# A change to a kernel

A Trainium2 kernel in raw Bass. Each change is traced through the code before it is run; then its result is given, and at the end why.

## The inputs

The reference program's inputs, by name, type and shape:

~~~text
r_item_emb_d128: float32 [2048, 128]
r_item_id: int32 [2048]
r_likes_level: int32 [2048]
r_views_level: int32 [2048]
r_item_seq: int32 [2048, 50]
L0_rec_item_table: float32 [91718, 128]
L0_rec_cate_table: float32 [11, 128]
L0_rec_mm_w: float32 [128, 128]
L0_rec_mm_b: float32 [128]
L0_rec_mm_ln_g: float32 [128]
L0_rec_mm_ln_b: float32 [128]
L0_rec_aw1: float32 [512, 64]
L0_rec_ab1: float32 [64]
L0_rec_aw2: float32 [64, 1]
L0_rec_ab2: float32 [1]
L0_rec_se_w1: float32 [5, 2]
L0_rec_se_b1: float32 [2]
L0_rec_se_w2: float32 [2, 5]
L0_rec_se_b2: float32 [5]
L0_rec_bil_W: float32 [4, 128, 128]
L0_rec_cross_K: float32 [2, 1920, 1920]
L0_rec_cross_bias: float32 [2, 1920]
L0_rec_w1: float32 [1920, 512]
L0_rec_b1: float32 [512]
L0_rec_ln1g: float32 [512]
L0_rec_ln1b: float32 [512]
L0_rec_w2: float32 [512, 256]
L0_rec_b2: float32 [256]
L0_rec_ln2g: float32 [256]
L0_rec_ln2b: float32 [256]
L0_rec_w3: float32 [256, 1]
L0_rec_b3: float32 [1]
~~~

## The kernel

This version passes the check below. Parts that the changes do not touch are left out, as marked.

~~~python
from contextlib import ExitStack
import concourse.bass as bass
from concourse import mybir
ALU = mybir.AluOpType
ACT = mybir.ActivationFunctionType
AX = mybir.AxisListType
F32 = mybir.dt.float32
F32R = mybir.dt.float32r
I32 = mybir.dt.int32
P = 128
EMB = 128
SEQ = 50
HID = 64
FIELDS = 5
FEATS = FIELDS + FIELDS * (FIELDS - 1) // 2
TILES = (2, 4, 4, 4, 2)
CHUNKS = len(TILES)
BASE = tuple(sum(TILES[:c]) for c in range(CHUNKS))
TPC = max(TILES)
NB = TPC * P
GRP = 10
SUB = 5
NG = SEQ // GRP
KG = 5
UNITS = FEATS // KG
H1 = 512
H2 = 256
RING = 3
SBUFS = 3
BANKS = 3
EPS = 1e-5
WEIGH_SPLIT = 4
LEAST = -3.0e38
MASKED = -1.0e9
DMA = 16
ROWS = {}
# ... lines 37 to 42 left out
NROWS = _at
IMG_ROWS = ROWS["ab1"][0]
COLS = {}
_at = 0
for _name, _n in (("g1", 4), ("lb1", 4), ("g2", 2), ("lb2", 2), ("w3", 2), ("cb", 2 * FEATS), ("ab1t", 1), ("aw2h", 2)):
    COLS[_name] = (_at, _at + _n)
    _at += _n
NCOLS = _at
BLOCKS = 2 * FEATS * UNITS
STREAM = BLOCKS + FEATS
STEPS = 2 * FEATS
GROUP_STEPS = {
    4: [[1 + 6 * j + g for g in range(NG)] for j in range(4)],
    2: [[1 + 12 * j + 2 * g for g in range(NG)] for j in range(2)],
}
class Step:
    def __init__(self, chunk, k):
        self.chunk, self.k = chunk, k
        self.layer, self.n = (None, None) if chunk is None else divmod(k, FEATS)
        self.grp = self.open = self.summed = None
        self.fetch = self.aim = self.swing = self.share = self.neg = None
        self.fold = self.gate = self.lift = self.pair = None
        self.fc = TILES[chunk - 1] if chunk else 0
def make_plan():
    lead = 3
# ... lines 68 to 75 left out
        at = open_steps + STEPS * (c - 1)
# ... lines 77 to 80 left out
        s, last = ks[0], ks[-1]
# ... lines 82 to 100 left out
def link(eng, sem, ins):
    ins.then_inc(sem, 1)
    eng.wait_ge(sem, 1).then_inc(sem, -1)
def build(nc, idx_d, table_d, cate_d, embT_d, rows_d, cols_d, mmw_d, aw1_d, bil_d, kx_d, w1_d, w2_d, out_d, ntiles):
    assert sum(TILES) == ntiles
    with ExitStack() as ctx:
        def sb(name, shape, dt=F32):
            return ctx.enter_context(nc.sbuf_tensor(name, shape, dt))
        def ps(name, shape):
            return ctx.enter_context(nc.psum_tensor(name, shape, F32))
        def sem(name):
            return ctx.enter_context(nc.semaphore(name))
        dnn_d = nc.dram_tensor("dnn_scratch", (FEATS, P, ntiles, P), F32, kind="Internal").ap()
        img_d = nc.dram_tensor("img_scratch", (ntiles, P, EMB), F32, kind="Internal").ap()
        xps = ps("xps", [P, BANKS + 1, 512])
        FCB = BANKS
        mps = xps[:, FCB, :]
# ... lines 118 to 136 left out
        S = sb("S", [P, SBUFS, FIELDS, EMB])
# ... lines 138 to 144 left out
        corr = sb("corr", [P, NG])
# ... lines 146 to 153 left out
        eps = tiny[:, 8:9]
        se2 = tiny[:, 17:19]
        z5 = tiny[:, 19:24]
        g5 = tiny[:, 24:29]
        fstats = tiny[:, 29:35]
        acc = sb("acc", [P, 2, EMB])
        tgt = sb("tgt", [P, EMB])
        fmv = sb("fmv", [P, TPC, 2])
        fsd = sb("fsd", [P, TPC])
        frstd = sb("frstd", [P, TPC])
        se10 = sb("se10", [P, 2 * FIELDS])
        dn = sb("dn", [P, TPC * H1 // P, P])
        h1 = dn[:].rearrange("p f b -> p (f b)").rearrange("p (t n) -> p t n", t=TPC)
        def h1_T(j):
            return h1[:, j, :].rearrange("p (k b) -> p k b", b=P)
        def h2(j):
            return h1[:, j, 0:H2]
        def g2T(pair, k):
            return h1[:, 2 * pair:2 * pair + 2, H2 + k * P:H2 + (k + 1) * P]
        logits = sb("logits", [P, ntiles])
        probs = sb("probs", [P, ntiles])
        ident = sb("ident", [P, P])
        rows = sb("rows", [P, NROWS - IMG_ROWS])
        cols = sb("cols", [P, NCOLS])
        A3 = sb("A3", [P, HID])
        A02 = sb("A02", [P, 2 * HID])
        A12 = sb("A12", [P, HID])
        bil = sb("bil", [P, 4, EMB])
        w2 = sb("w2", [P, H1 // P, H2])
        aw1 = xnew[:, 0:4 * HID].rearrange("p (q n) -> p q n", q=4)
        img_rows = eT[:, 0, 0:IMG_ROWS].rearrange("p (q n) -> p q n", q=3)
# ... lines 185 to 188 left out
        def row(name):
            a, b = ROWS[name]
            return rows[:, a - IMG_ROWS:b - IMG_ROWS]
        def col(name, k, n=1):
            a, _ = COLS[name]
            return cols[:, a + k:a + k + n]
# ... lines 195 to 234 left out
        weighed = sem("weighed")
        e_free = sem("e_free")
        sum_done = sem("sum_done")
        scaled = sem("scaled")
        hid_ready = sem("hid_ready")
        hps_free = sem("hps_free")
        score_ready = sem("score_ready")
        hist_done = sem("hist_done")
        lo_done = sem("lo_done")
        bank4_free = sem("bank4_free")
        m_ready = sem("m_ready")
        fvar_ready = sem("fvar_ready")
        fsd_ready = sem("fsd_ready")
        tgt_ready = sem("tgt_ready")
# ... lines 249 to 256 left out
        g_ready = sem("g_ready")
        fmm_ready = sem("fmm_ready")
        h2n_ready = sem("h2n_ready")
# ... lines 260 to 265 left out
        NCONST = 4
# ... lines 267 to 269 left out
        TOTAL = CHUNKS * STREAM
        def width(w):
            return KG * P if w % STREAM < BLOCKS else H1
        def split_slot(w):
            return w % RING
        def span(c):
            return TILES[c] * P
        def e_sub(g, u, s):
            return e[:, g * GRP + 2 * s + u, :]
        block = ctx.enter_context(nc.Block())
        @block.sync
        def _(sp):
# ... lines 282 to 290 left out
            for item in order:
# ... lines 292 to 297 left out
                else:
                    c, k = item[1:]
                    if k == 0:
                        sp.wait_ge(dnn_stored, DMA * (BASE[c] + TILES[c] - TILES[0]))
                    src = dnn_d[k, :, BASE[c]:BASE[c] + TILES[c], :].rearrange("p t b -> p (t b)")
                    sp.dma_start(raw[:, slot, 0:span(c)], src).then_inc(raw_landed[slot], DMA)
# ... lines 304 to 307 left out
        def _(pool):
            nc.gpsimd.memset(ident[:], 0.0).then_inc(ident_z, 1)
            pool.wait_ge(ident_z, 1).then_inc(ident_z, -1)
            nc.gpsimd.affine_select(out=ident[:], in_=ident[:], compare_op=ALU.not_equal, fill=1.0, base=0,
                                    pattern=[[-1, P]], channel_multiplier=1).then_inc(ident_ok, 1)
            pool.wait_ge(idx_in, DMA)
            def gather(dst, table, t, s, landed):
                nc.gpsimd.indirect_dma_start(
                    out=dst, out_offset=None, in_=table,
                    in_offset=bass.IndirectOffsetOnAxis(ap=idx_all[:, t, s:s + 1], axis=0),
                ).then_inc(landed, DMA)
            def features(t):
                pool.wait_ge(S_free, 1).then_inc(S_free, -1)
                b = t % SBUFS
                gather(S[:, b, 2, :], table_d, t, SEQ, feat_landed[b])
                gather(S[:, b, 0, :], cate_d, t, SEQ + 1, feat_landed[b])
                gather(S[:, b, 1, :], cate_d, t, SEQ + 2, feat_landed[b])
            features(0)
            for t in range(ntiles):
                for g in range(NG):
                    if g == 2 and t + 1 < ntiles:
                        features(t + 1)
                    if t:
                        pool.wait_ge(e_free, 1).then_inc(e_free, -1)
                    for s in range(g * GRP, (g + 1) * GRP):
                        gather(e[:, s, :], table_d, t, s, e_landed[g])
        @block.tensor
        def _(pe):
            mm = nc.tensor.matmul
            def images():
                pe.wait_ge(img_in, 3 * DMA)
                for t in range(ntiles):
                    last = mm(xps[:, t // 4, (t % 4) * P:(t % 4 + 1) * P], dn[:, t, :], mmw, start=True, stop=True)
                last.then_inc(img_mm, 1)
            def transposes(t, g, u, swing=False):
                if u == 0:
                    pe.wait_ge(e_landed[g], (t + 1) * (DMA * GRP))
                pe.wait_ge(tp_free, 1).then_inc(tp_free, -1)
                for s in range(SUB):
                    last = nc.tensor.transpose(tps[:, s * P:(s + 1) * P], e_sub(g, u, s), ident[:])
                if swing:
                    pe.wait_ge(tgt_ready, 1).then_inc(tgt_ready, -1)
                    last = nc.tensor.transpose(gps, tgt[:], ident[:])
                last.then_inc(tp_ready, 1)
            def head_turn():
                pe.wait_ge(tgt_ready, 1).then_inc(tgt_ready, -1)
                pe.wait_ge(tp_free, 1).then_inc(tp_free, -1)
                nc.tensor.transpose(gps, tgt[:], ident[:]).then_inc(tp_ready, 1)
            def hidden():
                pe.wait_ge(te_ready, 2).then_inc(te_ready, -2)
                pe.wait_ge(hps_free, 1).then_inc(hps_free, -1)
                for a, b in ((0, 512), (512, SUB * P)):
                    for u in range(2):
                        last = mm(hsum[u * HID:(u + 1) * HID, a:b], A12[:], eT[:, u, a:b], start=True, stop=False)
                    if b == SUB * P:
                        last.then_inc(eT_free, 2)
                    for u in range(2):
                        last = mm(hsum[u * HID:(u + 1) * HID, a:b], A3[:], teT[:, u, a:b], start=False, stop=True)
                last.then_inc(h_ready, 1)
            def score():
                pe.wait_ge(hid_ready, 1).then_inc(hid_ready, -1)
                for s in range(SUB):
                    last = mm(hscore[:, 2 * s:2 * s + 2], hidT[:, s * P:(s + 1) * P], col("aw2h", 0, 2), start=True, stop=True)
                last.then_inc(score_ready, 1)
            def head_share(t):
                par = t % 2
                pe.wait_ge(tT_ready, 1).then_inc(tT_ready, -1)
                pe.wait_ge(bank4_free, 1).then_inc(bank4_free, -1)
                mm(mps[:, P:2 * P], A02[:], tT[:, par, :], start=True, stop=True)
                mm(mps[:, 2 * P:2 * P + 1], tT[:, par, :], avec[:], start=True, stop=True).then_inc(m_ready, 1)
            def tail_turn(t):
                pe.wait_ge(se_ready, 1).then_inc(se_ready, -1)
                pe.wait_ge(tp_free, 1).then_inc(tp_free, -1)
                for f in range(FIELDS):
                    last = nc.tensor.transpose(tps[:, f * P:(f + 1) * P], S[:, t % SBUFS, f, :], ident[:])
                last.then_inc(tp_ready, 1)
            def tail_bilinear():
                pe.wait_ge(seT_ready, 1).then_inc(seT_ready, -1)
                pe.wait_ge(bank4_free, 1).then_inc(bank4_free, -1)
                for i in range(4):
                    last = mm(mps[:, i * P:(i + 1) * P], bil[:, i, :], dn[:, i, :], start=True, stop=True)
                last.then_inc(m_ready, 1)
            def products(c, layer, n, kg):
                Xh, Xl = (X0h, X0l) if layer == 0 else (X1h, X1l)
                nb = span(c)
                out = xps[:, n % BANKS, 0:nb]
                if kg == 0:
                    pe.wait_ge(bank_free, 1).then_inc(bank_free, -1)
                pe.wait_ge(w_ready, 1).then_inc(w_ready, -1)
                for i in range(KG):
                    k = kg * KG + i
                    if n == 0:
                        pe.wait_ge(x_ready, 1).then_inc(x_ready, -1)
                    wh, wl = Wh[:, kg, i * P:(i + 1) * P], Wl[:, kg, i * P:(i + 1) * P]
                    m0 = mm(out, wh, Xh[:, k, 0:nb], start=(k == 0), stop=False)
                    m1 = mm(out, wh, Xl[:, k, 0:nb], start=False, stop=False)
                    m2 = mm(out, wl, Xh[:, k, 0:nb], start=False, stop=(k == FEATS - 1))
                    if i == 0:
                        m0.then_inc(split_free, 1)
                        if c and layer == 0 and n == 0 and kg == 0:
                            m1.then_inc(x0_free, 1)
                if kg == UNITS - 1:
                    m2.then_inc(mm_done, 1)
            def w1_products(c):
                T = TILES[c]
# ... lines 413 to 434 left out
                for b in range(T, BANKS):
                    pe.wait_ge(bank_free, 1).then_inc(bank_free, -1)
            def fc_turn1(j, bank=FCB):
                pe.wait_ge(h1n_ready, 1).then_inc(h1n_ready, -1)
                if bank == FCB:
                    pe.wait_ge(bank4_free, 1).then_inc(bank4_free, -1)
                for k in range(H1 // P):
                    last = nc.tensor.transpose(xps[:, bank, k * P:(k + 1) * P], h1[:, j, k * P:(k + 1) * P], ident[:])
                last.then_inc(fT_ready, 1)
            def fc_w2(j, bank=FCB):
                pe.wait_ge(g_ready, 1).then_inc(g_ready, -1)
                if bank == FCB:
                    pe.wait_ge(bank4_free, 1).then_inc(bank4_free, -1)
                for k in range(H1 // P):
                    last = mm(xps[:, bank, 0:H2], h1_T(j)[:, k, :], w2[:, k, :], start=(k == 0), stop=(k == H1 // P - 1))
                last.then_inc(fmm_ready, 1)
            def fc_turn2(pair, bank=FCB):
                pe.wait_ge(h2n_ready, 1).then_inc(h2n_ready, -1)
                if bank == FCB:
                    pe.wait_ge(bank4_free, 1).then_inc(bank4_free, -1)
                for k in range(H2 // P):
                    for i in range(2):
                        at = (2 * k + i) * P
                        last = nc.tensor.transpose(xps[:, bank, at:at + P], h2(2 * pair + i)[:, k * P:(k + 1) * P], ident[:])
                last.then_inc(fT_ready, 1)
            def fc_w3(T):
                pe.wait_ge(g_ready, T // 2).then_inc(g_ready, -(T // 2))
                pe.wait_ge(bank4_free, 1).then_inc(bank4_free, -1)
                for j in range(T):
                    for k in range(H2 // P):
                        last = mm(mps[:, j:j + 1], g2T(j // 2, k)[:, j % 2, :], col("w3", k), start=(k == 0),
                                  stop=(k == H2 // P - 1))
                last.then_inc(fmm_ready, 1)
            def opening_step(p):
                if p.lift is not None:
                    tail_turn(p.lift)
                if p.open:
                    hidden()
                if p.grp:
                    transposes(*p.grp, 0)
                if p.open:
                    score()
                if p.grp:
                    transposes(*p.grp, 1, p.swing is not None)
                elif p.swing is not None:
                    head_turn()
                if p.share is not None:
                    head_share(p.share)
                if p.lift is not None:
                    tail_bilinear()
            def step(p):
                T, k = p.fc, p.k
                products(p.chunk, p.layer, p.n, 0)
                if T and 2 <= k < T + 2:
                    fc_turn1(k - 2)
                if T and k == T + 3:
                    fc_turn2(0)
                if p.lift is not None:
                    tail_turn(p.lift)
                if p.open:
                    hidden()
                if p.grp:
                    transposes(*p.grp, 0)
                products(p.chunk, p.layer, p.n, 1)
                if p.open:
                    score()
                if p.grp:
                    transposes(*p.grp, 1, p.swing is not None)
                elif p.swing is not None:
                    head_turn()
                if T and k == T + 4:
                    fc_w3(T)
                products(p.chunk, p.layer, p.n, 2)
                if T and 2 <= k < T + 2:
                    fc_w2(k - 2)
                if T > 2 and k == T + 3:
                    fc_turn2(1)
                if p.share is not None:
                    head_share(p.share)
                if p.lift is not None:
                    tail_bilinear()
            images()
            pe.wait_ge(ident_ok, 1)
# ... lines 518 to 526 left out
            T = TILES[-1]
            for j in range(T + 1):
                if j < T:
                    fc_turn1(j, j)
                if j:
                    fc_w2(j - 1, j - 1)
            for q in range(T // 2):
                fc_turn2(q, q)
            fc_w3(T)
            pe.wait_ge(probs_ready, 1).then_inc(probs_ready, -1)
            pe.wait_ge(bank4_free, 1).then_inc(bank4_free, -1)
            nc.tensor.transpose(xps[0:ntiles, FCB, 0:P], probs[:, :], ident[:]).then_inc(probsT_ready, 1)
        @block.scalar
        def _(act):
            af = nc.scalar.activation
            def done(ins):
                link(act, act_done, ins)
            def images():
                act.wait_ge(img_var, 1).then_inc(img_var, -1)
                af(img_sd, img_mv[:, :, 1], ACT.Sqrt, bias=eps[:]).then_inc(img_sd_ready, 1)
                act.wait_ge(img_norm, 1).then_inc(img_norm, -1)
                flat = dn[:].rearrange("p t n -> p (t n)")
                af(flat, flat, ACT.Gelu).then_inc(img_gelu, 1)
                act.wait_ge(img_gelu, 1).then_inc(img_gelu, -1)
                act.dma_start(img_d.rearrange("t p n -> p t n"), dn[:]).then_inc(img_stored, DMA)
                act.wait_ge(img_stored, DMA)
            def head_fetch(t):
                b = t % SBUFS
                act.dma_start(S[:, b, 3, :], img_d[t]).then_inc(img_landed[b], DMA)
            def copy_eT(u, swing=None):
                act.wait_ge(tp_ready, 1).then_inc(tp_ready, -1)
                act.wait_ge(eT_free, 1).then_inc(eT_free, -1)
                if swing is not None:
                    done(af(tT[:, swing % 2, :], gps, ACT.Copy))
                    act.sem_inc(tT_ready, 1)
                done(af(eT[:, u, :], tps, ACT.Copy))
                act.sem_inc(tp_free, 1)
                act.sem_inc(eT_ready, 1)
            def copy_tT(t):
                act.wait_ge(tp_ready, 1).then_inc(tp_ready, -1)
                done(af(tT[:, t % 2, :], gps, ACT.Copy))
                act.sem_inc(tp_free, 1)
                act.sem_inc(tT_ready, 1)
            def exps(g):
                act.wait_ge(sc_ready, 1).then_inc(sc_ready, -1)
                if g:
                    af(corr[:, g:g + 1], nmax[:, g - 1:g], ACT.Exp, scale=-1.0, bias=nmax[:, g:g + 1])
                done(af(pw[:], sc[:, g, :], ACT.Exp, bias=nmax[:, g:g + 1], accum_out=gsum[:, g:g + 1]))
                act.sem_inc(p_ready, 1)
            def weigh(g, part):
                for s in part:
                    x = e[:, g * GRP + s, :]
                    last = af(x, x, ACT.Copy, scale=pw[:, s:s + 1])
                if s == GRP - 1:
                    last.then_inc(weighed, 1)
            def tail_gate():
                act.wait_ge(gate_ready, 1).then_inc(gate_ready, -1)
                af(g5[:], g5[:], ACT.Exp, scale=-1.0).then_inc(gexp_ready, 1)
            def tail_copy(t):
                if 0 < t <= TILES[0]:
                    act.wait_ge(dn_free, 1).then_inc(dn_free, -1)
                elif t:
                    act.wait_ge(dnn_stored, DMA * (t - TILES[0]))
                act.wait_ge(tp_ready, 1).then_inc(tp_ready, -1)
                done(af(dn[:, 0:FIELDS, :].rearrange("p s b -> p (s b)"), tps, ACT.Copy))
                act.sem_inc(tp_free, 1)
                act.sem_inc(S_free, 1)
                act.sem_inc(seT_ready, 1)
            def tail_store(t):
                act.wait_ge(dn_full, 1).then_inc(dn_full, -1)
                act.dma_start(dnn_d[:, :, t, :].rearrange("f p b -> p f b"), dn[:, 0:FEATS, :]).then_inc(dnn_stored, DMA)
            def tail_hi(j):
                act.wait_ge(dn_full, 1).then_inc(dn_full, -1)
                af(X0h[:, :, j * P:(j + 1) * P], dn[:, 0:FEATS, :], ACT.Copy).then_inc(hi_done, 1)
            def w_hi(w):
                rs, n = raw_slot["w", w], width(w)
                act.wait_ge(raw_landed[rs], DMA).then_inc(raw_landed[rs], -DMA)
                if w > 1:
                    act.wait_ge(split_free, 1).then_inc(split_free, -1)
                af(Wh[:, split_slot(w), 0:n], raw[:, rs, 0:n], ACT.Copy).then_inc(hi_done, 1)
            def r_hi(c, k):
                rs = raw_slot["r", c, k]
                act.wait_ge(raw_landed[rs], DMA).then_inc(raw_landed[rs], -DMA)
                act.wait_ge(x0_free, 1).then_inc(x0_free, -1)
                af(X0h[:, k, 0:span(c)], raw[:, rs, 0:span(c)], ACT.Copy).then_inc(hi_done, 1)
            def x_hi(c, layer, n):
                act.wait_ge(xnew_ready, 1).then_inc(xnew_ready, -1)
                Xh = X1h if layer == 0 else X0h
                af(Xh[:, n, 0:span(c)], xnew[:, 0:span(c)], ACT.Copy).then_inc(xhi_done, 1)
            def fc_sd(T):
                act.wait_ge(fvar_ready, 1).then_inc(fvar_ready, -1)
                af(fsd[:, 0:T], fmv[:, 0:T, 1], ACT.Sqrt, bias=eps[:]).then_inc(fsd_ready, 1)
            def fc_gelu1(j, bank=FCB):
                act.wait_ge(fT_ready, 1).then_inc(fT_ready, -1)
                for k in range(H1 // P):
                    last = af(h1_T(j)[:, k, :], xps[:, bank, k * P:(k + 1) * P], ACT.Gelu, scale=col("g1", k), bias=col("lb1", k))
                done(last)
                if bank == FCB:
                    act.sem_inc(bank4_free, 1)
                act.sem_inc(g_ready, 1)
            def fc_gelu2(pair, bank=FCB):
                act.wait_ge(fT_ready, 1).then_inc(fT_ready, -1)
                for k in range(H2 // P):
                    last = af(g2T(pair, k), xps[:, bank, 2 * k * P:2 * (k + 1) * P].rearrange("p (t b) -> p t b", t=2),
                              ACT.Gelu, scale=col("g2", k), bias=col("lb2", k))
                done(last)
                if bank == FCB:
                    act.sem_inc(bank4_free, 1)
                act.sem_inc(g_ready, 1)
            def unit(c, b):
                if c * STREAM + b + 2 < TOTAL:
                    w_hi(c * STREAM + b + 2)
            def opening_step(p):
                if p.fetch is not None:
                    head_fetch(p.fetch)
                if p.summed:
                    weigh(p.summed[1], range(WEIGH_SPLIT, GRP))
                if p.gate is not None:
                    tail_gate()
                if p.lift is not None:
                    tail_copy(p.lift)
                if p.grp:
                    copy_eT(0)
                    copy_eT(1, p.swing)
                elif p.swing is not None:
                    copy_tT(p.swing)
                if p.pair is not None:
                    tail_hi(p.pair)
                if p.open:
                    exps(p.open[1])
                    weigh(p.open[1], range(0, WEIGH_SPLIT))
            def step(p):
                c, k, T = p.chunk, p.k, p.fc
                if c and k == 0:
                    r_hi(c, FEATS - 1)
                unit(c, 3 * k)
                if p.fetch is not None:
                    head_fetch(p.fetch)
                if T > 2 and k == T + 4:
                    fc_gelu2(1)
                if p.summed:
                    weigh(p.summed[1], range(WEIGH_SPLIT, GRP))
                if p.layer and p.n == 0:
                    x_hi(c, 0, FEATS - 1)
                if p.gate is not None:
                    tail_gate()
                if p.lift is not None:
                    tail_copy(p.lift)
                if p.grp:
                    copy_eT(0)
                unit(c, 3 * k + 1)
                if T and 2 <= k < T + 2:
                    fc_gelu1(k - 2)
                if T and k == T + 3:
                    fc_gelu2(0)
                if p.pair is not None:
                    tail_store(p.pair)
                if p.grp:
                    copy_eT(1, p.swing)
                elif p.swing is not None:
                    copy_tT(p.swing)
                unit(c, 3 * k + 2)
                if p.n:
                    x_hi(c, p.layer, p.n - 1)
                if T and k in (1, T + 2):
                    fc_sd(T)
                if p.open:
                    exps(p.open[1])
                    weigh(p.open[1], range(0, WEIGH_SPLIT))
            def w1_stage(c):
                for k in range(FEATS):
                    unit(c, BLOCKS + k)
                    if k == 0:
                        x_hi(c, 1, FEATS - 1)
                    if c + 1 < CHUNKS and k:
                        r_hi(c + 1, k - 1)
# ... lines 703 to 715 left out
                w1_stage(c)
            T = TILES[-1]
            fc_sd(T)
            for j in range(T):
                fc_gelu1(j, j)
            fc_sd(T)
            for q in range(T // 2):
                fc_gelu2(q, q)
            act.wait_ge(logits_ready, 1).then_inc(logits_ready, -1)
            af(probs[:], logits[:], ACT.Exp, scale=-1.0).then_inc(lexp_ready, 1)
        @block.vector
        def _(dve):
            v = nc.vector
            def done(ins):
                link(dve, dve_done, ins)
            def images():
                dve.wait_ge(img_mm, 1).then_inc(img_mm, -1)
                psum = xps[:].rearrange("p k n -> p (k n)").rearrange("p (t n) -> p t n", n=EMB)
                def wide(q):
                    return img_rows[:, q:q + 1, :].to_broadcast([P, ntiles, EMB])
# ... lines 736 to 748 left out
                done(v.tensor_tensor(dn[:], dn[:], wide(1), ALU.mult))
                v.tensor_tensor(dn[:], dn[:], wide(2), ALU.add).then_inc(img_norm, 1)
            def head_aim(t):
                par, b = t % 2, t % SBUFS
                dve.wait_ge(img_landed[b], (t // SBUFS + 1) * DMA)
                dve.wait_ge(feat_landed[b], (t // SBUFS + 1) * (3 * DMA))
                done(v.tensor_tensor(tgt[:], S[:, b, 2, :], S[:, b, 3, :], ALU.add))
                dve.sem_inc(tgt_ready, 1)
                done(v.tensor_scalar(keep[:, par, :], idx_all[:, t, 0:SEQ], 0.0, None, ALU.not_equal))
                done(v.tensor_scalar(mbias[:, par, :], idx_all[:, t, 0:SEQ], 0.0, MASKED, ALU.is_equal, ALU.mult))
            def head_neg(t):
                par = t % 2
                dve.wait_ge(m_ready, 1).then_inc(m_ready, -1)
                done(v.tensor_scalar(negT[:, par, :], mps[:, P:2 * P], col("ab1t", 0), -1.0, ALU.add, ALU.mult))
                done(v.tensor_scalar(cb[:, par:par + 1], mps[:, 2 * P:2 * P + 1], aconst[:], None, ALU.add))
                dve.sem_inc(bank4_free, 1)
            def times_target(t, u):
                par = t % 2
                dve.wait_ge(eT_ready, 1).then_inc(eT_ready, -1)
                v.tensor_tensor(teT[:, u, :].rearrange("p (s b) -> p s b", s=SUB), eT[:, u, :].rearrange("p (s b) -> p s b", s=SUB),
                                tT[:, par:par + 1, :].to_broadcast([P, SUB, P]), ALU.mult).then_inc(te_ready, 1)
            def hidden_max(t):
                par = t % 2
                dve.wait_ge(h_ready, 1).then_inc(h_ready, -1)
                v.tensor_tensor(hidT.rearrange("p (s b) -> p s b", s=SUB), hsum.rearrange("p (s b) -> p s b", s=SUB),
                                negT[:, par:par + 1, :].to_broadcast([P, SUB, P]), ALU.max).then_inc(hid_ready, 1)
            def softmax_max(t, g):
                par = t % 2
                k = slice(g * GRP, (g + 1) * GRP)
                dve.wait_ge(score_ready, 1).then_inc(score_ready, -1)
                done(v.scalar_tensor_tensor(out=sc[:, g, :], in0=hscore, scalar=cb[:, par:par + 1], in1=keep[:, par, k],
                                            op0=ALU.add, op1=ALU.mult))
                dve.sem_inc(hps_free, 1)
                done(v.tensor_tensor(sc[:, g, :], sc[:, g, :], mbias[:, par, k], ALU.add))
                done(v.tensor_reduce(gmax[:], sc[:, g, :], AX.X, ALU.max))
                before = nmax[:, g - 1:g] if g else -LEAST
                v.tensor_scalar(nmax[:, g:g + 1], gmax[:], -1.0, before, ALU.mult, ALU.min).then_inc(sc_ready, 1)
            def softmax_sum(g):
                dve.wait_ge(p_ready, 1).then_inc(p_ready, -1)
                if g == 0:
                    done(v.tensor_copy(rsum[:, 0:1], gsum[:, 0:1]))
                else:
                    done(v.scalar_tensor_tensor(out=rsum[:, g:g + 1], in0=rsum[:, g - 1:g], scalar=corr[:, g:g + 1],
                                                in1=gsum[:, g:g + 1], op0=ALU.mult, op1=ALU.add))
                if g == NG - 1:
                    done(v.reciprocal(rinv[:], rsum[:, g:g + 1]))
            def history_sum(g, out, a, b, n):
                at = g * GRP
                x = e[:, at + a:at + a + n, :]
                v.tensor_tensor(x if out is None else out, x if out is None else e[:, at + a, :],
                                e[:, at + b:at + b + n, :] if out is None else e[:, at + b, :], ALU.add).then_inc(hist_done, 1)
            def history_step():
                dve.wait_ge(hist_done, 1).then_inc(hist_done, -1)
            def history_end(par, g):
                history_step()
                if g:
                    done(v.scalar_tensor_tensor(out=acc[:, par, :], in0=acc[:, par, :], scalar=corr[:, g:g + 1],
                                                in1=e[:, g * GRP, :], op0=ALU.mult, op1=ALU.add))
                dve.sem_inc(e_free, 1)
            def history(t, g):
                par = t % 2
                softmax_sum(g)
                dve.wait_ge(weighed, 1).then_inc(weighed, -1)
                history_sum(g, None, 0, 5, 5)
                history_step()
                history_sum(g, None, 0, 2, 2)
                history_step()
                history_sum(g, None, 0, 1, 1)
                history_step()
                history_sum(g, acc[:, par, :] if g == 0 else e[:, g * GRP, :], 0, 4, 1)
                history_end(par, g)
            def tail_fold(t):
                b = t % SBUFS
                done(v.tensor_scalar(S[:, b, 4, :], acc[:, t % 2, :], rinv[:], None, ALU.mult))
                done(v.tensor_reduce(z5[:], S[:, b, :, :], AX.X, ALU.add))
                w1v = row("se_w1").rearrange("p (j f) -> p j f", j=2)
                done(v.scalar_tensor_tensor(out=se10[:].rearrange("p (j f) -> p j f", j=2),
                                            in0=z5[:].rearrange("p (o f) -> p o f", o=1).to_broadcast([P, 2, FIELDS]),
                                            scalar=1.0 / EMB, in1=w1v, op0=ALU.mult, op1=ALU.mult))
                done(v.tensor_reduce(se2[:], se10[:].rearrange("p (j f) -> p j f", j=2), AX.X, ALU.add))
                done(v.tensor_tensor(se2[:], se2[:], row("se_b1"), ALU.add))
                done(v.tensor_scalar(se2[:], se2[:], 0.0, None, ALU.max))
                w2v = row("se_w2").rearrange("p (f j) -> p f j", j=2)
                done(v.tensor_tensor(se10[:].rearrange("p (f j) -> p f j", j=2),
                                     se2[:].rearrange("p (o j) -> p o j", o=1).to_broadcast([P, FIELDS, 2]), w2v, ALU.mult))
                done(v.tensor_reduce(g5[:], se10[:].rearrange("p (f j) -> p f j", j=2), AX.X, ALU.add))
                done(v.tensor_tensor(g5[:], g5[:], row("se_b2"), ALU.add))
                dve.sem_inc(gate_ready, 1)
            def tail_gate_apply(t):
                b = t % SBUFS
                dve.wait_ge(gexp_ready, 1).then_inc(gexp_ready, -1)
                done(v.tensor_scalar(g5[:], g5[:], 1.0, None, ALU.add))
                done(v.reciprocal(g5[:], g5[:]))
                done(v.tensor_tensor(S[:, b, :, :], S[:, b, :, :],
                                     g5[:].rearrange("p (f o) -> p f o", o=1).to_broadcast([P, FIELDS, EMB]), ALU.mult))
                dve.sem_inc(se_ready, 1)
            def tail_pairs():
                dve.wait_ge(m_ready, 1).then_inc(m_ready, -1)
                at = FIELDS
                for i in range(4):
                    n = FIELDS - 1 - i
                    v.tensor_tensor(dn[:, at:at + n, :], dn[:, i + 1:FIELDS, :],
                                    mps[:, i * P:(i + 1) * P].rearrange("p (o b) -> p o b", o=1).to_broadcast([P, n, P]),
                                    ALU.mult).then_inc(dve_done, 1)
                    at += n
                dve.wait_ge(dve_done, 4).then_inc(dve_done, -4)
                dve.sem_inc(bank4_free, 1)
                dve.sem_inc(dn_full, 1)
            def tail_lo(j):
                dve.wait_ge(hi_done, 1).then_inc(hi_done, -1)
                hi = X0h[:, :, j * P:(j + 1) * P].bitcast(F32)
                done(v.tensor_tensor(X0l[:, :, j * P:(j + 1) * P], dn[:, 0:FEATS, :], hi, ALU.subtract))
                dve.sem_inc(dn_free, 1)
            def w_lo(w):
                rs, slot, n = raw_slot["w", w], split_slot(w), width(w)
                dve.wait_ge(hi_done, 1).then_inc(hi_done, -1)
                v.tensor_tensor(Wl[:, slot, 0:n], raw[:, rs, 0:n], Wh[:, slot, 0:n].bitcast(F32),
                                ALU.subtract).then_inc(lo_done, 1)
            def w_out():
                dve.wait_ge(lo_done, 1).then_inc(lo_done, -1)
                dve.sem_inc(w_ready, 1)
                dve.sem_inc(raw_free, 1)
            def r_lo(c, k):
                rs = raw_slot["r", c, k]
                dve.wait_ge(hi_done, 1).then_inc(hi_done, -1)
                done(v.tensor_tensor(X0l[:, k, 0:span(c)], raw[:, rs, 0:span(c)], X0h[:, k, 0:span(c)].bitcast(F32), ALU.subtract))
                dve.sem_inc(x_ready, 1)
                dve.sem_inc(raw_free, 1)
            def x_sum(c, n):
                nb = span(c)
                v.tensor_tensor(xnew[:, 0:nb], X0h[:, n, 0:nb].bitcast(F32), X0l[:, n, 0:nb].bitcast(F32), ALU.add).then_inc(sum_done, 1)
            def x_scale(c, layer, n):
                nb = span(c)
                dve.wait_ge(sum_done, 1).then_inc(sum_done, -1)
                dve.wait_ge(mm_done, 1).then_inc(mm_done, -1)
                v.scalar_tensor_tensor(out=xnew[:, 0:nb], in0=xps[:, n % BANKS, 0:nb], scalar=col("cb", layer * FEATS + n),
                                       in1=xnew[:, 0:nb], op0=ALU.add, op1=ALU.mult).then_inc(scaled, 1)
            def x_end(c, layer, n):
                nb = span(c)
                dve.wait_ge(scaled, 1).then_inc(scaled, -1)
                dve.sem_inc(bank_free, 1)
                if layer == 1:
                    done(v.tensor_tensor(xnew[:, 0:nb], xnew[:, 0:nb], X1h[:, n, 0:nb].bitcast(F32), ALU.add))
                    done(v.tensor_tensor(xnew[:, 0:nb], xnew[:, 0:nb], X1l[:, n, 0:nb].bitcast(F32), ALU.add))
                dve.sem_inc(xnew_ready, 1)
            def x_lo(c, layer, n):
                nb = span(c)
                Xh, Xl = (X1h, X1l) if layer == 0 else (X0h, X0l)
                dve.wait_ge(xhi_done, 1).then_inc(xhi_done, -1)
                done(v.tensor_tensor(Xl[:, n, 0:nb], xnew[:, 0:nb], Xh[:, n, 0:nb].bitcast(F32), ALU.subtract))
                dve.sem_inc(x_ready, 1)
            def unit(c, b):
                if c * STREAM + b + 2 < TOTAL:
                    w_lo(c * STREAM + b + 2)
            def unit_out(c, b):
                if c * STREAM + b + 2 < TOTAL:
                    w_out()
            def fc_stats(j, x):
                done(v.bn_stats(fstats[:], x))
                done(v.bn_aggr(fmv[:, j, :], fstats[:]))
            def fc_rstd(T):
                dve.wait_ge(fsd_ready, 1).then_inc(fsd_ready, -1)
                done(v.reciprocal(frstd[:, 0:T], fsd[:, 0:T]))
            def fc_norm(j, x):
                return v.tensor_scalar(x, x, fmv[:, j, 0:1], frstd[:, j:j + 1], ALU.subtract, ALU.mult)
            def fc_norms1(T):
                fc_rstd(T)
                for j in range(T):
                    fc_norm(j, h1[:, j, :]).then_inc(h1n_ready, 1)
            def fc_bias2(j, bank=FCB):
                dve.wait_ge(fmm_ready, 1).then_inc(fmm_ready, -1)
                done(v.tensor_tensor(h2(j), xps[:, bank, 0:H2], row("b2"), ALU.add))
                if bank == FCB:
                    dve.sem_inc(bank4_free, 1)
            def fc_norms2(T):
                fc_rstd(T)
                for j in range(0, T, 2):
                    done(fc_norm(j, h2(j)))
                    fc_norm(j + 1, h2(j + 1)).then_inc(h2n_ready, 1)
            def fc_logits(c):
                dve.wait_ge(fmm_ready, 1).then_inc(fmm_ready, -1)
                done(v.tensor_scalar(logits[:, BASE[c]:BASE[c] + TILES[c]], mps[:, 0:TILES[c]], row("b3"), None, ALU.add))
                dve.sem_inc(bank4_free, 1)
            def h1_bias(b):
                done(v.tensor_tensor(h1[:, b, :], xps[:, b, :], row("b1"), ALU.add))
                dve.sem_inc(bank_free if b < BANKS else bank4_free, 1)
            def h1_rest(c):
                dve.wait_ge(mm_done, 1).then_inc(mm_done, -1)
                for b in range(1, TILES[c]):
                    h1_bias(b)
                if TILES[c] < BANKS:
                    dve.sem_inc(bank_free, BANKS - TILES[c])
            def opening_step(p):
                if p.neg is not None:
                    head_neg(p.neg)
                if p.summed:
                    history(*p.summed)
                if p.open:
                    hidden_max(p.open[0])
                if p.pair is not None:
                    tail_pairs()
                if p.open:
                    softmax_max(*p.open)
                if p.grp:
                    times_target(p.grp[0], 0)
                    times_target(p.grp[0], 1)
                if p.gate is not None:
                    tail_gate_apply(p.gate)
                if p.fold is not None:
                    tail_fold(p.fold)
                if p.aim is not None:
                    head_aim(p.aim)
                if p.pair is not None:
                    tail_lo(p.pair)
            def step(p):
# ... lines 964 to 986 left out
                if p.open:
                    hidden_max(p.open[0])
                unit(c, 3 * k + 1)
                unit_out(c, 3 * k + 1)
                if p.layer and p.n == 0:
                    x_lo(*prev)
                if p.pair is not None:
                    tail_pairs()
                if p.open:
                    softmax_max(*p.open)
                if p.grp:
                    times_target(p.grp[0], 0)
                unit(c, 3 * k + 2)
# ... lines 1000 to 1010 left out
                if T and k == 0:
                    for j in range(T):
                        fc_stats(j, h1[:, j, :])
                    dve.sem_inc(fvar_ready, 1)
                if T and k == 1:
                    fc_norms1(T)
                if T and 3 <= k < T + 2:
                    fc_stats(k - 3, h2(k - 3))
                if T and k == T + 2:
                    fc_norms2(T)
                if T and k == T + 4:
                    fc_logits(c - 1)
            def w1_stage(c):
                for k in range(FEATS):
                    if k == 0:
                        x_sum(c, FEATS - 1)
                        x_scale(c, 1, FEATS - 1)
                        x_end(c, 1, FEATS - 1)
                    if k == FEATS - 1:
                        dve.wait_ge(mm_done, 1).then_inc(mm_done, -1)
                        h1_bias(0)
                    unit(c, BLOCKS + k)
                    unit_out(c, BLOCKS + k)
                    if k == 0:
                        x_lo(c, 1, FEATS - 1)
                    if c + 1 < CHUNKS and k:
                        r_lo(c + 1, k - 1)
# ... lines 1038 to 1092 left out
def kernel(**inputs):
# ... lines 1094 to 1099 left out
    def column(name):
        return x[name].reshape(-1, 1)
# ... lines 1102 to 1106 left out
    cols = {"g1": x["ln1g"], "lb1": x["ln1b"], "g2": x["ln2g"], "lb2": x["ln2b"], "w3": x["w3"], "cb": x["cross_bias"],
            "ab1t": np.tile(x["ab1"], 2), "aw2h": np.concatenate([x["aw2"].reshape(-1), blank, blank, x["aw2"].reshape(-1)])}
# ... lines 1109 to 1125 left out
    for name, a in host.items():
        a = np.ascontiguousarray(a)
        arrays[f"in_{name}"] = a
        args.append(nc.dram_tensor(f"in_{name}", a.shape, mybir.dt.from_np(a.dtype), kind="ExternalInput").ap())
    out = nc.dram_tensor("out_probs", (tiles, P), F32, kind="ExternalOutput").ap()
# ... lines 1131 to 1134 left out
~~~

## The check

Each version is built for the chip and then run in the instruction-level simulator with its race detector on. The run must end, and the outputs must be finite and agree with the reference within bounds. A version can fail by a data race, a semaphore race, a deadlock, NaN or inf, wrong values, a read of memory that it has not written, or a refusal by the build. The simulator fills memory that was never written with NaN and refuses most reads of bytes that still belong to an earlier tile.

## Change 1, to the kernel above

~~~diff
--- before.py
+++ after.py
@@ -13,7 +13,7 @@
 HID = 64
 FIELDS = 5
 FEATS = FIELDS + FIELDS * (FIELDS - 1) // 2
-TILES = (2, 4, 4, 4, 2)
+TILES = (2, 3, 4, 4, 3)
 CHUNKS = len(TILES)
 BASE = tuple(sum(TILES[:c]) for c in range(CHUNKS))
 TPC = max(TILES)
@@ -53,6 +53,7 @@
 STEPS = 2 * FEATS
 GROUP_STEPS = {
     4: [[1 + 6 * j + g for g in range(NG)] for j in range(4)],
+    3: [[1 + 8 * j + g + g // 3 for g in range(NG)] for j in range(3)],
     2: [[1 + 12 * j + 2 * g for g in range(NG)] for j in range(2)],
 }
 class Step:
@@ -157,6 +158,7 @@
         g5 = tiny[:, 24:29]
         fstats = tiny[:, 29:35]
         acc = sb("acc", [P, 2, EMB])
+        hist = sb("hist", [P, EMB])
         tgt = sb("tgt", [P, EMB])
         fmv = sb("fmv", [P, TPC, 2])
         fsd = sb("fsd", [P, TPC])
@@ -168,8 +170,10 @@
             return h1[:, j, :].rearrange("p (k b) -> p k b", b=P)
         def h2(j):
             return h1[:, j, 0:H2]
-        def g2T(pair, k):
-            return h1[:, 2 * pair:2 * pair + 2, H2 + k * P:H2 + (k + 1) * P]
+        def pairs(T):
+            return [range(2 * q, min(2 * q + 2, T)) for q in range((T + 1) // 2)]
+        def g2T(js, k):
+            return h1[:, js[0]:js[-1] + 1, H2 + k * P:H2 + (k + 1) * P]
         logits = sb("logits", [P, ntiles])
         probs = sb("probs", [P, ntiles])
         ident = sb("ident", [P, P])
@@ -239,7 +243,6 @@
         hid_ready = sem("hid_ready")
         hps_free = sem("hps_free")
         score_ready = sem("score_ready")
-        hist_done = sem("hist_done")
         lo_done = sem("lo_done")
         bank4_free = sem("bank4_free")
         m_ready = sem("m_ready")
@@ -448,21 +451,21 @@
                 for k in range(H1 // P):
                     last = mm(xps[:, bank, 0:H2], h1_T(j)[:, k, :], w2[:, k, :], start=(k == 0), stop=(k == H1 // P - 1))
                 last.then_inc(fmm_ready, 1)
-            def fc_turn2(pair, bank=FCB):
+            def fc_turn2(js, bank=FCB):
                 pe.wait_ge(h2n_ready, 1).then_inc(h2n_ready, -1)
                 if bank == FCB:
                     pe.wait_ge(bank4_free, 1).then_inc(bank4_free, -1)
                 for k in range(H2 // P):
-                    for i in range(2):
-                        at = (2 * k + i) * P
-                        last = nc.tensor.transpose(xps[:, bank, at:at + P], h2(2 * pair + i)[:, k * P:(k + 1) * P], ident[:])
+                    for i, j in enumerate(js):
+                        at = (len(js) * k + i) * P
+                        last = nc.tensor.transpose(xps[:, bank, at:at + P], h2(j)[:, k * P:(k + 1) * P], ident[:])
                 last.then_inc(fT_ready, 1)
             def fc_w3(T):
-                pe.wait_ge(g_ready, T // 2).then_inc(g_ready, -(T // 2))
+                pe.wait_ge(g_ready, len(pairs(T))).then_inc(g_ready, -len(pairs(T)))
                 pe.wait_ge(bank4_free, 1).then_inc(bank4_free, -1)
                 for j in range(T):
                     for k in range(H2 // P):
-                        last = mm(mps[:, j:j + 1], g2T(j // 2, k)[:, j % 2, :], col("w3", k), start=(k == 0),
+                        last = mm(mps[:, j:j + 1], g2T([j], k)[:, 0, :], col("w3", k), start=(k == 0),
                                   stop=(k == H2 // P - 1))
                 last.then_inc(fmm_ready, 1)
             def opening_step(p):
@@ -488,7 +491,7 @@
                 if T and 2 <= k < T + 2:
                     fc_turn1(k - 2)
                 if T and k == T + 3:
-                    fc_turn2(0)
+                    fc_turn2(pairs(T)[0])
                 if p.lift is not None:
                     tail_turn(p.lift)
                 if p.open:
@@ -508,7 +511,7 @@
                 if T and 2 <= k < T + 2:
                     fc_w2(k - 2)
                 if T > 2 and k == T + 3:
-                    fc_turn2(1)
+                    fc_turn2(pairs(T)[1])
                 if p.share is not None:
                     head_share(p.share)
                 if p.lift is not None:
@@ -530,8 +533,8 @@
                     fc_turn1(j, j)
                 if j:
                     fc_w2(j - 1, j - 1)
-            for q in range(T // 2):
-                fc_turn2(q, q)
+            for q, js in enumerate(pairs(T)):
+                fc_turn2(js, q)
             fc_w3(T)
             pe.wait_ge(probs_ready, 1).then_inc(probs_ready, -1)
             pe.wait_ge(bank4_free, 1).then_inc(bank4_free, -1)
@@ -624,10 +627,11 @@
                 if bank == FCB:
                     act.sem_inc(bank4_free, 1)
                 act.sem_inc(g_ready, 1)
-            def fc_gelu2(pair, bank=FCB):
+            def fc_gelu2(js, bank=FCB):
                 act.wait_ge(fT_ready, 1).then_inc(fT_ready, -1)
+                n = len(js)
                 for k in range(H2 // P):
-                    last = af(g2T(pair, k), xps[:, bank, 2 * k * P:2 * (k + 1) * P].rearrange("p (t b) -> p t b", t=2),
+                    last = af(g2T(js, k), xps[:, bank, n * k * P:n * (k + 1) * P].rearrange("p (t b) -> p t b", t=n),
                               ACT.Gelu, scale=col("g2", k), bias=col("lb2", k))
                 done(last)
                 if bank == FCB:
@@ -663,7 +667,7 @@
                 if p.fetch is not None:
                     head_fetch(p.fetch)
                 if T > 2 and k == T + 4:
-                    fc_gelu2(1)
+                    fc_gelu2(pairs(T)[1])
                 if p.summed:
                     weigh(p.summed[1], range(WEIGH_SPLIT, GRP))
                 if p.layer and p.n == 0:
@@ -678,7 +682,7 @@
                 if T and 2 <= k < T + 2:
                     fc_gelu1(k - 2)
                 if T and k == T + 3:
-                    fc_gelu2(0)
+                    fc_gelu2(pairs(T)[0])
                 if p.pair is not None:
                     tail_store(p.pair)
                 if p.grp:
@@ -719,8 +723,8 @@
             for j in range(T):
                 fc_gelu1(j, j)
             fc_sd(T)
-            for q in range(T // 2):
-                fc_gelu2(q, q)
+            for q, js in enumerate(pairs(T)):
+                fc_gelu2(js, q)
             act.wait_ge(logits_ready, 1).then_inc(logits_ready, -1)
             af(probs[:], logits[:], ACT.Exp, scale=-1.0).then_inc(lexp_ready, 1)
         @block.vector
@@ -792,31 +796,16 @@
                                                 in1=gsum[:, g:g + 1], op0=ALU.mult, op1=ALU.add))
                 if g == NG - 1:
                     done(v.reciprocal(rinv[:], rsum[:, g:g + 1]))
-            def history_sum(g, out, a, b, n):
-                at = g * GRP
-                x = e[:, at + a:at + a + n, :]
-                v.tensor_tensor(x if out is None else out, x if out is None else e[:, at + a, :],
-                                e[:, at + b:at + b + n, :] if out is None else e[:, at + b, :], ALU.add).then_inc(hist_done, 1)
-            def history_step():
-                dve.wait_ge(hist_done, 1).then_inc(hist_done, -1)
-            def history_end(par, g):
-                history_step()
-                if g:
-                    done(v.scalar_tensor_tensor(out=acc[:, par, :], in0=acc[:, par, :], scalar=corr[:, g:g + 1],
-                                                in1=e[:, g * GRP, :], op0=ALU.mult, op1=ALU.add))
-                dve.sem_inc(e_free, 1)
             def history(t, g):
                 par = t % 2
                 softmax_sum(g)
                 dve.wait_ge(weighed, 1).then_inc(weighed, -1)
-                history_sum(g, None, 0, 5, 5)
-                history_step()
-                history_sum(g, None, 0, 2, 2)
-                history_step()
-                history_sum(g, None, 0, 1, 1)
-                history_step()
-                history_sum(g, acc[:, par, :] if g == 0 else e[:, g * GRP, :], 0, 4, 1)
-                history_end(par, g)
+                x = e[:, g * GRP:(g + 1) * GRP, :].rearrange("p s d -> p d s")
+                done(v.tensor_reduce(hist[:] if g else acc[:, par, :], x, AX.X, ALU.add))
+                dve.sem_inc(e_free, 1)
+                if g:
+                    done(v.scalar_tensor_tensor(out=acc[:, par, :], in0=acc[:, par, :], scalar=corr[:, g:g + 1],
+                                                in1=hist[:], op0=ALU.mult, op1=ALU.add))
             def tail_fold(t):
                 b = t % SBUFS
                 done(v.tensor_scalar(S[:, b, 4, :], acc[:, t % 2, :], rinv[:], None, ALU.mult))
@@ -922,9 +911,10 @@
                     dve.sem_inc(bank4_free, 1)
             def fc_norms2(T):
                 fc_rstd(T)
-                for j in range(0, T, 2):
-                    done(fc_norm(j, h2(j)))
-                    fc_norm(j + 1, h2(j + 1)).then_inc(h2n_ready, 1)
+                for js in pairs(T):
+                    if len(js) > 1:
+                        done(fc_norm(js[0], h2(js[0])))
+                    fc_norm(js[-1], h2(js[-1])).then_inc(h2n_ready, 1)
             def fc_logits(c):
                 dve.wait_ge(fmm_ready, 1).then_inc(fmm_ready, -1)
                 done(v.tensor_scalar(logits[:, BASE[c]:BASE[c] + TILES[c]], mps[:, 0:TILES[c]], row("b3"), None, ALU.add))
~~~

### Trace

1. The diff in order.
 - `TILES` becomes (2,3,4,4,3), sum still 16; BASE is (0,2,5,9,13), with TPC 4 and NB 512.
 - `GROUP_STEPS[3]` is added.
 - `hist` is added in SBUF, 512 bytes per partition.
 - `pairs(T)` and `g2T(js, k)` replace the pair index.
 - `hist_done` goes, along with the in-place tree over `e`.
 - `fc_turn2`, `fc_w3`, `fc_gelu2`, `fc_norms2` and the closing loops take a range of tiles. They touch, among others, xps banks 0, 1 and 3, h1 (the bytes of `dn`), `h2n_ready`, `fT_ready`, `g_ready`, `fmm_ready` and `bank4_free`.
 - `history` becomes one `tensor_reduce` plus one `scalar_tensor_tensor`.

2. History reduction. `x = e[...].rearrange("p s d -> p d s")` has shape [128,128,10], with innermost step 128 elements. AX.X over s leaves [128,128], the shape of `hist[:]` or `acc[:, par, :]`. Partitions stay in dim 0, which the SBUF page requires, and the destinations are F32. For g=0 `acc` is written directly. For g=1, 2 and 4, `hist` is written under `done`, then read as `in1` by an instruction that is itself under `done`. Thus both the read after write and the next overwrite are waited for. `e_free` rises after the reduce has completed, and nothing reads e later in that group. The `weighed` wait remains, so ACT's scaling comes first. All uses of `hist_done` went with the helpers. This place is sound.

3. Odd pair arithmetic. `pairs(3)` = [0..1],[2..2]; `pairs(4)` and `pairs(2)` give the old pairs. For js=[2], PE writes columns k*128 for k=0,1. Gelu reads `n*k*P:n*(k+1)*P` with n=1, the same columns. `g2T([2], k)` is h1[:,2:3,256+128k:...], which `g2T([j], k)[:, 0, :]` reads for j=2. `fc_norms2(3)` raises `h2n_ready` twice, against two turns; `fc_w3` takes `g_ready` 2, against two gelus. Counts and shapes agree.

4. Closing part with T=3. `fc_turn1(j, j)` uses banks 0, 1, 2, none equal to FCB=3. `fc_turn2` uses banks 0 and 1, after `h2n_ready`, which follows the bias reads. The vector engine's closing lines are left out. The printed PE and ACT counts match each other: three turns and three gelu1, then two and two.

5. Bank tokens in W1. With T=3 `h1_bias(0..2)` gives three `bank_free`, and `BANKS - TILES[c]` adds none. On PE, `range(T, BANKS)` is empty. The part of `w1_products` that is left out is not guessed at.

6. Bank 3 in the pipelined steps. `bank4_free` acts as one token: each PE user takes it and its reader returns it. With fc width T, step k=T+3 on PE ends with `fc_turn2(pairs(T)[1])`, then `head_share(p.share)`, then `tail_bilinear()`. Who returns the token after the second `fc_turn2`? `fc_gelu2(pairs(T)[1])`, which ACT issues at k==T+4, behind `unit(c, 3 * k)`. Can ACT get there while PE is still in step T+3?

7. Count it for chunk 2: fc = TILES[1] = 3, T+3 = 6, STREAM = 105. At k=7 ACT runs `unit(2, 21)`, that is `w_hi(233)`. Each `w_hi` with w>1 takes one `split_free`, so this is the 232nd. PE gives one per block at the first matmul (`if i == 0: m0.then_inc(split_free, 1)`). Reckoning one per W1 block too, as a balanced stream needs, blocks 0 to 230 have given 231 by the end of step 6. The 232nd comes from block 231, `products` kg=0 of step 7. ACT therefore cannot reach `fc_gelu2` until PE has left step 6. Any bank-3 user placed after the second `fc_turn2` in step T+3 closes a cycle.

8. Does a share fall there? `make_plan` is partly left out. The printed `at = open_steps + STEPS * (c - 1)` puts chunk c's tiles in the steps of chunk c-1. Chunk 3's four tiles start at k=1,7,13,19 of chunk 2. Chunk 4's three tiles start at 1,9,17 of chunk 3, whose fc width is 4 and whose critical step is 7. Call the share's offset from a tile's first group d.

9. Bound d by printed code. `hidden_max` of the first group needs negT. The share ends its PE step and `head_neg` opens the DVE step (visible in `opening_step`), so d cannot exceed 0. In the passing kernel chunk 2 had fc width 4 and hosted four tiles; d=0 would put the second tile's share at step 7 = T+3, the very cycle of step 7. That kernel passes, so d is not 0. On the other side `lead = 3` suggests at most three steps before the group. `head_fetch` and `head_aim` must precede: DVE aims at the end of a step, and the swing on PE waits `tgt_ready`, so the swing falls in a later step than the aim. That leaves d=-1 or d=-2 if the aim is not earlier than -3.

10. Try both.
 - d=-1: chunk 2, second tile starting at 7, share at k=6 = T+3 with T=3. PE issues `fc_turn2([2])`, then `head_share` waits `bank4_free`. ACT in step 7 waits `split_free` ahead of `fc_gelu2`, and PE never issues step 7's products. DVE cannot return the token either, since bank 3's content is read by ACT.
 - d=-2: chunk 3, second tile starting at 9, share at k=7 = T+3 with T=4. The same cycle forms.

 Before the change, critical step 7 met starts 1,7,13,19 or 1,13. With d=-1 the shares were at 0,6,12,18 or 0,12, and none was 7. The new widths bring the two together under either offset.

11. Correction to the weight of step 9: an offset of -3 would escape (k=4 and k=6), but needs fetch, aim, swing and share inside a lead of three. Aim and swing alone take separate steps, so this looks excluded unless the lead is used otherwise in the lines left out.

12. Remaining places. `dn` reuse: in chunk 3 the first tile's last group moves to k=6, later than 5 before, while fc reads still end at k=8. In chunk 2 they end at 7. Neither gets tighter. Space: `hist` adds 512 bytes; several allocations are left out, so no total can be formed.

13. Weighing. The reduction, the odd pair and the closing banks are consistent. The bank-3 token meets a cycle of waits: PE on `bank4_free`, ACT on `split_free` ahead of the gelu that would free it. It needs no particular timing. The forecast is a deadlock, most likely in chunk 2 at step 6. The reservation is the unprinted part of the plan.

Verdict before the run: it deadlocks (chance of passing: 14 in 100).

### Result

The version deadlocked.

~~~text
DeadlockException: Deadlock detected!
simulate(): machine quiescent with 5 timeline(s) still parked — deadlock:
  Core 0: ACT waits for PE, PE waits for ACT.
  Core 0: ACT is stuck at I-17683 (EventSemaphore, just before kernel.py:609): split_free (Sem122) is 0 and must be >= 1. PE I-9275 (Matmult, kernel.py:405) would add 1, but comes 5 instructions after I-9270, where PE is stuck; 293 more instructions would add to it.
  Core 0: PE is stuck at I-9270 (EventSemaphore, just before kernel.py:379): bank4_free (Sem158) is 0 and must be >= 1. ACT I-17689 (EventSemaphore, just before kernel.py:582) would add 1, but comes 7 instructions after I-17683, where ACT is stuck; 39 more instructions would add to it.
  Core 0: PL is stuck at I-3035 (EventSemaphore, just before kernel.py:318): e_free (Sem151) is 0 and must be >= 1. DVE I-23929 (EventSemaphore, just before kernel.py:807) would add 1, but comes 26 instructions after I-23903, where DVE is stuck; 30 more instructions would add to it.
  Core 0: DVE is stuck at I-23903 (EventSemaphore, just before kernel.py:854): hi_done (Sem123) is 0 and must be >= 1. ACT I-17684 (Activation, kernel.py:609) would add 1, but comes 1 instruction after I-17683, where ACT is stuck; 321 more instructions would add to it.
  Core 0: SP is stuck at I-595 (EventSemaphore, just before kernel.py:300): raw_free (Sem121) is 0 and must be >= 1. DVE I-23908 (EventSemaphore, just before kernel.py:873) would add 1, but comes 5 instructions after I-23903, where DVE is stuck; 321 more instructions would add to it.
~~~

## Trying a fix

Steps 7 and 10 found it. PE I-9270 is `head_share` in chunk 2, k=6, behind the second `fc_turn2`; ACT I-17683 is `w_hi(233)`; PE I-9275 opens step 7. `TILES[1]` = 3 set it off. The turn needs a place after that step's first products.

~~~diff
--- before.py
+++ after.py
@@ -493,4 +493,6 @@
                 if T and k == T + 3:
                     fc_turn2(pairs(T)[0])
+                if T > 2 and k == T + 4:
+                    fc_turn2(pairs(T)[1])
                 if p.lift is not None:
                     tail_turn(p.lift)
@@ -511,6 +513,4 @@
                 if T and 2 <= k < T + 2:
                     fc_w2(k - 2)
-                if T > 2 and k == T + 3:
-                    fc_turn2(pairs(T)[1])
                 if p.share is not None:
                     head_share(p.share)
~~~

`products` of step 7 now feeds `split_free` before the turn takes the token. `head_neg` should return it behind DVE's I-23903; swapping the turn and the share within step 6 would therefore still deadlock. `fc_gelu2` then frees bank 3 for `fc_w3`. Token counts and space stay equal. A `tail_bilinear` at T+3 would be a new cycle, but the group steps make that unlikely. The unprinted closing lines with three tiles remain the main risk. Chance of passing: 80 in 100.

The patched version passed the check.

The run confirms that moving the second `fc_turn2` behind the first `products` of step T+4 breaks the cycle; it was not run on a chip. It cures the fault. It gives up issuing that turn a step before its gelu, also where T is 4 and no share met it. That `head_neg` comes behind the DVE wait follows from the first message: it waits for the `m_ready` of the share that PE had not yet issued, and DVE, which runs in order, was stuck at I-23903 instead. The swap within step 6 was not tested. That no `tail_bilinear` falls at T+3 rests on left-out lines of the plan.

## Why change 1 failed

A one-token semaphore must not stay taken across work whose issue its release waits for, if another taker stands in between. The rule follows from the wait order of PE and ACT in the code. Before the change T+3 was 7 wherever a second `fc_turn2` was issued in a step, and the shares likely fell at 0, 6, 12, 18 or 0, 12. A chip would hang too; the Trainium skill's page "Debugging Trainium Hangs" names unsatisfiable semaphore waits as a cause.

The trace in hindsight. Steps 6, 7 and 10 decided it: the token held across the step, the 232nd `split_free` from block 231, and the share at k=6.

Step 12 is false: "moves to k=6, later than 5 before". Chunk 3 then hosted `TILES[4]` = 2 tiles, so the first tile's last group was at 1+2*4=9; it is now earlier. "Neither gets tighter" is false too: that tile's last group is three steps closer to the fc reads, which by the step's own count end at k=8.

The offset in steps 9 to 11 rested on the left-out plan. The message's line number 379, instruction spacing and counts put the share in step 6 of chunk 2, which gives d=-1 and excludes -2 and -3 for a second tile that starts at 7. Step 7's W1 increments also leaned on left-out lines; the message's remaining count agrees with one per block. Step 2's "For g=1, 2 and 4" omits g=3: with `NG` = 5, `hist` is written for g=1 to 4; its conclusion is unchanged.

To carry over. When a change of tile counts shifts steps that are keyed to T, list for each step every taker of a one-token bank semaphore, and check that the previous holder's release does not wait, through the other engine's queue, on work PE issues after the next taker.
